# A change to a kernel

A Trainium2 kernel in raw Bass for eight cores. Each change is traced through the code before it is run; then its result is given, and at the end why.

## The inputs

From the reference program:

~~~python
kernel_name = 'mk_recurrent_d1_jaxref_2048_9c1908'
def setup_inputs(seed: int = 0):
    np.random.seed(seed)
    _w = jnp.asarray
    def _L0_attn_setup():
        import jax, jax.numpy as jnp
        import numpy as np
        B, T, FEATS, HEAD = (2, 2048, 2048, 16)
        DIM_HEAD = FEATS // HEAD
        EPS = float(jnp.finfo(jnp.float32).eps)
        def _rms_norm(u, g):
            return u * jax.lax.rsqrt(jnp.mean(u * u, axis=-1, keepdims=True) + EPS) * g
        key = jax.random.key(seed)
        kx, kw = jax.random.split(key)
        x = jax.random.normal(kx, (B, T, FEATS), dtype=jnp.float32)
        W = jax.random.normal(kw, (FEATS, FEATS), dtype=jnp.float32) / np.sqrt(FEATS)
        g1 = jnp.ones((DIM_HEAD,), dtype=jnp.float32)
        g2 = jnp.ones((DIM_HEAD,), dtype=jnp.float32)
        g3 = jnp.ones((DIM_HEAD,), dtype=jnp.float32)
        return {'x': x, 'W': W, 'g1': g1, 'g2': g2, 'g3': g3}
    _L0_attn_in = _L0_attn_setup()
    def _L0_ffn_setup():
        import jax, jax.numpy as jnp
        import numpy as np
        HIDDEN = 2048
        INTER = 8192
        B, S = (4, 1024)
        def _qmatmul(x, w_int8, scale):
            y = jnp.einsum('bsh,ho->bso', x, w_int8.astype(x.dtype))
            return y * scale
        key = jax.random.key(seed)
        ks = jax.random.split(key, 7)
        x = jax.random.normal(ks[0], (B, S, HIDDEN), dtype=jnp.float32)
        w_gate = jax.random.randint(ks[1], (HIDDEN, INTER), -128, 128, dtype=jnp.int32).astype(jnp.int8)
        w_up = jax.random.randint(ks[2], (HIDDEN, INTER), -128, 128, dtype=jnp.int32).astype(jnp.int8)
        w_down = jax.random.randint(ks[3], (INTER, HIDDEN), -128, 128, dtype=jnp.int32).astype(jnp.int8)
        s_gate = jax.random.uniform(ks[4], (INTER,), dtype=jnp.float32) * 0.02 + 0.001
        s_up = jax.random.uniform(ks[5], (INTER,), dtype=jnp.float32) * 0.02 + 0.001
        s_down = jax.random.uniform(ks[6], (HIDDEN,), dtype=jnp.float32) * 0.02 + 0.001
        return {'x': x, 'w_gate': w_gate, 'w_up': w_up, 'w_down': w_down, 's_gate': s_gate, 's_up': s_up, 's_down': s_down}
    _L0_ffn_in = _L0_ffn_setup()
    _d = {
        "L0_attn_x": _L0_attn_in["x"],
        "L0_attn_W": _L0_attn_in["W"],
        "L0_attn_g1": _L0_attn_in["g1"],
        "L0_attn_g2": _L0_attn_in["g2"],
        "L0_attn_g3": _L0_attn_in["g3"],
        "L0_ffn_w_gate": _L0_ffn_in["w_gate"],
        "L0_ffn_w_up": _L0_ffn_in["w_up"],
        "L0_ffn_w_down": _L0_ffn_in["w_down"],
        "L0_ffn_s_gate": _L0_ffn_in["s_gate"],
        "L0_ffn_s_up": _L0_ffn_in["s_up"],
        "L0_ffn_s_down": _L0_ffn_in["s_down"],
    }
    _x0 = _d["L0_attn_x"]
    _d["L0_attn_x"] = jax.random.normal(jax.random.fold_in(jax.random.key(seed), 1), (4, 2048, 2048), dtype=_x0.dtype)
    del _x0
    return _d
~~~

## The kernel

This version passes the check below. Parts that the changes do not touch are left out, as marked.

~~~python
import numpy as np
import ml_dtypes
import concourse.bass as bass
import concourse.mybir as mybir
from concourse.bass_utils import run_bass_kernel_spmd
from contextlib import ExitStack
F32 = mybir.dt.float32
BF16 = mybir.dt.bfloat16
I8 = mybir.dt.int8
AF = mybir.ActivationFunctionType
AX = mybir.AxisListType
ALU = mybir.AluOpType
KB = 1024
NTB = 16
NH = 16
NT = 2048
NC = 2048
ITOT = 8192
SEMAPHORES = (
    "ident_in", "small_in", "consts_set", "gq_set",
    "x_in0", "x_in1", "x_in2", "x_in3", "x_hi0", "x_hi1", "x_hi2", "x_hi3", "xT_in0", "xT_in1",
    "first_in0", "first_in1", "first_in2", "first_gate", "first_up", "first_tanh", "first_gated", "first_fused",
    "ln_part", "ln_mean", "ln_set", "ln_rstd", "xn_half", "xn_set", "xn_turned", "xnT_set", "xnT_copied",
    "w_done", "w_sq", "w_red", "w_rs", "rn_set",
    "shift_max", "shift_set",
    "rnT_in0", "rnT_in1", "rnTq_set", "att_done", "exp_done",
    "cs_done", "cs_kept", "cs_copied", "s_all", "rs_set", "sel_set", "f_high", "f_set", "f_turned", "frow_set", "f_spread", "fbc_set", "z_set", "y_done", "y_set",
    "early_gate", "early_up", "early_tanh", "early_gated", "early_fused",
    "s_done", "s_staged", "s_out0", "s_out1",
    "sd_in", "gu_done", "silu_set", "fuse_set",
    "dn_group", "dn_done", "dn_scaled", "dn_silu", "dn_gated", "dn_out",
)
def build():
    nc = bass.Bass("TRN2", target_bir_lowering=False)
    x_in = nc.dram_tensor("x_in", [NT, NC], F32, kind="ExternalInput")
    wt_in = nc.dram_tensor("wt_in", [NC, NC], F32, kind="ExternalInput")
    ws_in = nc.dram_tensor("ws_in", [NC, NC], F32, kind="ExternalInput")
    g1_in = nc.dram_tensor("g1_in", [128, 1], F32, kind="ExternalInput")
    g2_in = nc.dram_tensor("g2_in", [128, 1], F32, kind="ExternalInput")
    g3_in = nc.dram_tensor("g3_in", [128, 1], F32, kind="ExternalInput")
    wgu_in = nc.dram_tensor("wgu_in", [64, 128, 2, 16, 128], I8, kind="ExternalInput")
    wd_in = nc.dram_tensor("wd_in", [64, 128, 4, 512], I8, kind="ExternalInput")
    sg_in = nc.dram_tensor("sg_in", [128, 64], F32, kind="ExternalInput")
    su_in = nc.dram_tensor("su_in", [128, 64], F32, kind="ExternalInput")
    sd_in = nc.dram_tensor("sd_in", [1, NC], F32, kind="ExternalInput")
    id_in = nc.dram_tensor("id_in", [128, 128], BF16, kind="ExternalInput")
    out_hbm = nc.dram_tensor("out", [1024, NC], F32, kind="ExternalOutput")
    s_dram = nc.dram_tensor("s_dram", [1024, NC], BF16, kind="Internal")
    base = (nc.sbuf_base + 31) & ~31
    def sb(name, shape, dtype, off):
        return nc.alloc_sbuf_tensor_at(name, shape, dtype, offset=base + off)
    xnT_lo = sb("xnT_lo", [128, 16, 1024], BF16, 0)
    rn = sb("rn", [128, 16, 2048], BF16, 32 * KB)
    whT = sb("whT", [128, 16, 2048], BF16, 96 * KB)
    E = sb("E", [128, 24, 1024], BF16, 96 * KB)
    fuse_a = sb("fuse_a", [128, 4, 1024], BF16, 192 * KB)
    fuse_b = sb("fuse_b", [128, 2, 1024], BF16, 202 * KB + 864)
    XS = sb("XS", [128, 2560], BF16, 202 * KB + 864)
    fuse_c = sb("fuse_c", [128, 2, 1024], BF16, 156 * KB)
    fuse_d = sb("fuse_d", [128, 56, 1024], BF16, 32 * KB)
    fuse_e = sb("fuse_e", [128, 1024], BF16, 150 * KB)
    wgu_first = [sb(f"wgu_first{i}", [128, 2, 16, 128], BF16, o * KB)
                 for i, o in enumerate((80, 88, 72))]
    wgu = [sb(f"wgu{i}", [128, 2, 16, 128], BF16, 160 * KB + i * 8 * KB) for i in range(4)]
    wdb = [sb(f"wdb{i}", [128, 4, 512], BF16, 160 * KB + i * 4 * KB) for i in range(8)]
    silu_t = [sb(f"silu_t{i}", [128, 512], F32, 144 * KB + 2 * KB * i) for i in range(2)]
    sd_bc = sb("sd_bc", [128, 2048], F32, 0)
    xr_t = [sb(f"xr_t{i}", [128, 512], F32, 8 * KB + i * 2 * KB) for i in range(4)]
    s_sb = [sb(f"s_sb{i}", [128, 512], BF16, 16 * KB + i * KB) for i in range(4)]
    dsc = [sb(f"dsc{i}", [128, 512], F32, 20 * KB + i * 2 * KB) for i in range(2)]
    dsl = [sb(f"dsl{i}", [128, 512], F32, 24 * KB + i * 2 * KB) for i in range(2)]
    outs_t = [sb(f"outs_t{i}", [128, 512], F32, o * KB) for i, o in enumerate((28, 30, 144, 146))]
    x_t = [sb(f"x_t{i}", [128, 2048], F32, o)
           for i, o in enumerate((160 * KB, 168 * KB, 192 * KB, 32 * KB))]
    xn_t = [sb(f"xn_t{i}", [128, 2048], BF16, 176 * KB + i * 4 * KB) for i in range(2)]
    xnT_t = [sb(f"xnT_t{i}", [128, 16, 128], BF16, 184 * KB + i * 4 * KB) for i in range(2)]
    rnT = [sb(f"rnT{i}", [128, 16, 128], BF16, 160 * KB + i * 4 * KB) for i in range(2)]
    rnTq = [sb(f"rnTq{i}", [128, 16, 128], BF16, 168 * KB + i * 4 * KB) for i in range(2)]
    f_bc = sb("f_bc", [128, 1024], F32, 144 * KB)
    sel = sb("sel", [16, 8, 128], BF16, 148 * KB)
    early_e = sb("early_e", [128, 512], F32, 152 * KB)
    early_g = sb("early_g", [128, 512], F32, 154 * KB)
    ws = [sb(f"ws{i}", [128, 2048], BF16, o * KB) for i, o in enumerate(
        (160, 164, 168, 172, 128, 132, 136, 140, 104))]
    w_sq = [sb(f"w_sq{i}", [128, 512], F32, 203 * KB + i * 2 * KB) for i in range(2)]
    s_stage = [sb(f"s_stage{i}", [128, 2048], BF16, 96 * KB + i * 4 * KB) for i in range(2)]
    sml = 200 * KB
    gv = sb("gv", [128, 4], F32, sml + 64)
    ln_part = [sb(f"ln_part{i}", [128, 4, 6], F32, sml + 640 + 128 * i) for i in range(2)]
    ln_mv = [sb(f"ln_mv{i}", [128, 2], F32, sml + 96 + 32 * i) for i in range(2)]
    ln_sb = [sb(f"ln_sb{i}", [128, 2], F32, sml + 160 + 448 * i) for i in range(2)]
    S1 = [sb(f"S1_{i}", [128, 16], F32, sml + 192 + 64 * i) for i in range(2)]
    S2 = [sb(f"S2_{i}", [128, 16], F32, sml + 320 + 64 * i) for i in range(2)]
    Sc = sb("Sc", [128, 16], F32, sml + 448)
    rS = [sb(f"rS{i}", [128, 16], F32, sml + o) for i, o in enumerate((512, 2432))]
    f_hl = sb("f_hl", [128, 16], BF16, sml + 2304)
    shift = sb("shift", [128, 2], F32, sml + 576)
    ones_c = sb("ones_c", [128, 1], BF16, sml)
    eps = sb("eps", [128, 2], F32, sml + 32)
    rmsS = [sb(f"rmsS{i}", [128, 4], F32, sml + 896 + 32 * i) for i in range(2)]
    rsv = [sb(f"rsv{i}", [128, 8], F32, sml + 960 + 32 * i) for i in range(2)]
    sgv = sb("sgv", [128, 64], F32, sml + 1024)
    suv = sb("suv", [128, 64], F32, sml + 1280)
    ident = sb("ident", [128, 128], BF16, sml + 1536)
    gr1 = sb("gr1", [128, 128], F32, sml + 1792)
    hsg = sb("hsg", [128, 16], F32, sml + 2816)
    hgu = sb("hgu", [128, 16], F32, sml + 2560)
    frow = sb("frow", [16, 128], BF16, sml + 1792)
    gr2 = sb("gr2", [128, 128], F32, sml + 2304)
    with ExitStack() as ctx:
        PS = ctx.enter_context(nc.psum_tensor("PS", [128, 4096], F32))
        sem = {n: ctx.enter_context(nc.semaphore(n)) for n in SEMAPHORES}
        x_ld = [sem["x_in0"], sem["x_in1"], sem["x_in2"], sem["x_in3"]]
        x_hi = [sem["x_hi0"], sem["x_hi1"], sem["x_hi2"], sem["x_hi3"]]
        xT_ld = [sem["xT_in0"], sem["xT_in1"]]
        wt_ld = [ctx.enter_context(nc.semaphore(f"wt_in{i}")) for i in range(8)]
        ws_ld = [ctx.enter_context(nc.semaphore(f"ws_in{i}")) for i in range(16)]
        wgu_ld = [ctx.enter_context(nc.semaphore(f"wgu_in{i}")) for i in range(4)]
        wd_ld = [ctx.enter_context(nc.semaphore(f"wd_in{i}")) for i in range(8)]
        xr_ld = [ctx.enter_context(nc.semaphore(f"xr_in{i}")) for i in range(4)]
        sb_ld = [ctx.enter_context(nc.semaphore(f"sb_in{i}")) for i in range(4)]
        o_st = [ctx.enter_context(nc.semaphore(f"out_st{i}")) for i in range(4)]
        rnT_ld = [sem["rnT_in0"], sem["rnT_in1"]]
        s_st = [sem["s_out0"], sem["s_out1"]]
        block = ctx.enter_context(nc.Block())
        UNITS = ([(tb, q) for q in range(4) for tb in range(4)]
                 + [(tb, q) for tb in range(4, 14) for q in range(4)]
                 + [(14, 0), (14, 1), (15, 0), (15, 1), (14, 2), (14, 3), (15, 2), (15, 3)])
        def unit_bank(i):
            return 512 * ((i + 2) % 6)
        def x_place(tb):
            return tb if tb < 4 else tb % 2
        def x_landed(tb):
            return 16 if tb < 4 else 16 * ((tb - 4) // 2 + 2)
        def last_unit(tb):
            return max(i for i, (tile, q) in enumerate(UNITS) if tile == tb)
        def turn_bank(tb, grp):
            return (2 + 4 * (tb == 1) + grp) % 8
        SLOTS = 24
        def row_block(row):
            return (row + 8) % 16
        def slot_of(s):
            if s < 16:
                return 8 + s // 2, 8 * (s % 2)
            return s - 16, 0
        def column_blocks(s):
            rb, first = slot_of(s)
            if not first:
                return (0, 4)
            return (12, 8) if rb < 12 else (12,)
        def e_slot(h, row):
            return (16 * h + row) % 24
        def first_bank(b, up):
            return 512 * ((6, 0, 4)[b] + up)
        EARLY = 19
        Y_SLOT = (8, 9, 10, 11, 12, 13, 14, 15, 16, 17, 19, 20, 22, 23)
        FILL = (1, 1, 3, 1, 3, 3, 3, 3, 2, 2, 2, 2, 1, 1, 1, 1, 1, 1, 0, 0, 0, 0, 0, 0)
        FILL_0 = (8,) * 2 + (3, 3, 2) * 4 + (2,) * 4 + (1,) * 4 + (2,) * 2
        SUMS = {17: (8, 9, 10, 11), 18: (0, 1), 19: (2,), 20: (3, 4), 21: (5,), 22: (6, 7)}
        def unit_in(h):
            return h + 1
        def U(e):
            return (1, 3, 5)[e] if e < 3 else e + 3
        LATE = EARLY + 3
        def wgu_place(blk):
            return 2 + blk % 2 if blk < 11 else blk % 4
        def wgu_loads(blk):
            return sum(wgu_place(b) == wgu_place(blk) for b in range(blk + 1))
        def fuse_at(blk):
            if blk < 4:
                return fuse_a[:, blk, :]
            if blk < 6:
                return fuse_c[:, blk - 4, :]
            if blk == 10:
                return fuse_e[:, :]
            if blk == 63:
                return fuse_b[:, 0, :]
            return fuse_d[:, {6: 5, 7: 7, 8: 1, 9: 3, 11: 0, 12: 2, 13: 4, 14: 6}.get(blk, blk - 7), :]
        def early_bank(e):
            return 512 * {0: 6, 17: 0}.get(e, 4)
        def late_bank(u):
            return 1024 * ((u - LATE) % 4)
        def down_bank(rt):
            return 512 * ((rt + 4) % 8)
        WS_ORDER = tuple(range(2, 15)) + (1, 15, 0)
        def ws_half(fc, half):
            if fc == 1:
                return fuse_b[:, half, :]
            if 2 <= fc < 7 or fc == 15:
                return rn[:, 2 * min(fc, 7) + half, 1024:2048]
            return ws[fc - 7 if fc else 8][:, 1024 * half:1024 * (half + 1)]
        @block.tensor
        def pe(t):
            t.wait_ge(sem["ident_in"], 16)
            def turn_xn(tb, grp):
# ... lines 196 to 202 left out
                for kk in range(4):
                    k = grp * 4 + kk
                    mm = t.matmul(
                        PS[:, ofs + kk * 128:ofs + (kk + 1) * 128],
                        xn_t[tb % 2][:, 128 * k:128 * (k + 1)], ident[:, :],
                        start=True, stop=True)
                mm.then_inc(sem["xn_turned"], 1)
# ... lines 210 to 276 left out
            def y_matmul(h, m):
                row, n = divmod(m, 2)
                if n == 0:
                    t.wait_ge(sem["z_set"], 16 * h + row + 1)
                if m == 0:
                    t.wait_ge(sem["fbc_set"], h + 1)
                mm = t.matmul(PS[:, 3072 + 512 * n:3584 + 512 * n],
                              rn[:, h, 128 * row_block(row):128 * (row_block(row) + 1)],
                              E[:, e_slot(h, row), 512 * n:512 * (n + 1)],
                              start=(row == 0), stop=(row == 15))
                if m == 31:
                    mm.then_inc(sem["y_done"], 1)
            def early_matmul(e, m):
# ... lines 290 to 304 left out
                elif m == 16:
                    if 2 <= e <= 16:
                        t.wait_ge(sem["frow_set"], e - 1)
                    elif e == 18:
                        t.wait_ge(sem["frow_set"], NH)
                mm = t.matmul(PS[:, pofs:pofs + 512], wgu[wgu_place(blk)][:, up, k, :],
                              xnT_lo[:, k, 512 * half:512 * (half + 1)],
                              start=(k == 0), stop=(k == 15))
# ... lines 313 to 316 left out
            def y_row(h, row):
                for n in range(2):
                    y_matmul(h, 2 * row + n)
            def turn_f(h):
                t.wait_ge(sem["f_set"], h + 1)
                t.wait_ge(sem["early_fused"], h + 2)
                t.matmul(PS[0:16, 2560:2688], f_hl[:, :], ident[:, :],
                         start=True, stop=True).then_inc(sem["f_turned"], 1)
            def spread_f(h):
                t.wait_ge(sem["frow_set"], h + 1)
                if h >= 1:
                    t.wait_ge(sem["y_set"], h)
                else:
                    t.wait_ge(sem["sel_set"], 1)
                for jb in range(8):
                    mm = t.matmul(PS[:, 3072 + 128 * jb:3072 + 128 * (jb + 1)], sel[:, jb, :],
                                  frow[:, :], start=True, stop=True)
                mm.then_inc(sem["f_spread"], 1)
# ... lines 335 to 407 left out
                        if 2 <= fc <= 11:
                            y_row(NH - 1, 4 + fc)
                        t.wait_ge(ws_ld[fc], 32)
                    lhsT = rn[:, fc, 128 * tb:128 * (tb + 1)]
                    for n in range(4):
                        mm = t.matmul(
                            PS[:, pofs + 512 * n:pofs + 512 * (n + 1)],
                            lhsT, ws_half(fc, n // 2)[:, 512 * (n % 2):512 * (n % 2 + 1)],
                            start=(fc == WS_ORDER[0]), stop=(fc == 0))
                    if fc == 0:
                        mm.then_inc(sem["s_done"], 1)
            for u in range(LATE, 128):
                blk, half = divmod(u, 2)
                pg = late_bank(u)
                w = wgu[wgu_place(blk)]
                if half == 0:
                    t.wait_ge(wgu_ld[wgu_place(blk)], 16 * wgu_loads(blk))
                if u == LATE:
                    t.wait_ge(sem["s_staged"], 7)
                elif u == LATE + 2:
                    t.wait_ge(sem["s_staged"], 8)
                elif u >= LATE + 4:
                    t.wait_ge(sem["fuse_set"], u - LATE - 3)
                for k in range(16):
                    t.matmul(PS[:, pg:pg + 512], w[:, 0, k, :],
                             xnT_lo[:, k, 512 * half:512 * (half + 1)],
                             start=(k == 0), stop=(k == 15))
                for k in range(16):
                    mm = t.matmul(PS[:, pg + 512:pg + 1024], w[:, 1, k, :],
                                  xnT_lo[:, k, 512 * half:512 * (half + 1)],
                                  start=(k == 0), stop=(k == 15))
                mm.then_inc(sem["gu_done"], 1)
            for oc in range(4):
                for q in range(12):
                    grp = 16 * oc + q
                    t.wait_ge(wd_ld[grp % 8], 16 * (grp // 8 + 1))
                    for rt in range(8):
                        if grp == 0:
                            t.wait_ge(sem["fuse_set"], 125 - LATE + rt // 2)
                        elif q == 0:
                            t.wait_ge(sem["dn_scaled"], 8 * (oc - 1) + rt + 1)
                        for u in range(4):
                            mm = t.matmul(PS[:, down_bank(rt):down_bank(rt) + 512],
                                          fuse_at(4 * q + u)[:, 128 * rt:128 * (rt + 1)],
                                          wdb[grp % 8][:, u, :],
                                          start=(q == 0 and u == 0), stop=False)
                        if rt == 7:
                            mm.then_inc(sem["dn_group"], 1)
                for rt in range(8):
                    for q in range(12, 16):
                        grp = 16 * oc + q
                        if rt == 0:
                            t.wait_ge(wd_ld[grp % 8], 16 * (grp // 8 + 1))
                            if grp == 15:
                                t.wait_ge(sem["fuse_set"], 128 - LATE)
                        for u in range(4):
                            mm = t.matmul(PS[:, down_bank(rt):down_bank(rt) + 512],
                                          fuse_at(4 * q + u)[:, 128 * rt:128 * (rt + 1)],
                                          wdb[grp % 8][:, u, :],
                                          start=False, stop=(q == 15 and u == 3))
                        if q == 15:
                            mm.then_inc(sem["dn_done"], 1)
                        elif rt == 7:
                            mm.then_inc(sem["dn_group"], 1)
        @block.vector
        def dve(v):
            def gains():
                v.wait_ge(sem["small_in"], 112)
                v.tensor_mul(gv[:, 2:3], gv[:, 0:1], gv[:, 1:2]).then_inc(sem["gq_set"], 1)
                v.wait_ge(sem["gq_set"], 1)
                v.tensor_scalar_mul(gv[:, 2:3], gv[:, 2:3], 0.08838834764831843).then_inc(sem["gq_set"], 1)
                v.tensor_mul(gr1[:, :], gr1[:, :], gr2[:, :]).then_inc(sem["shift_max"], 1)
                v.wait_ge(sem["shift_max"], 1)
                v.tensor_scalar_mul(gr2[:, :], gr1[:, :], -1.0).then_inc(sem["shift_max"], 1)
                v.wait_ge(sem["shift_max"], 2)
                v.tensor_tensor(gr1[:, :], gr1[:, :], gr2[:, :], ALU.max).then_inc(sem["shift_max"], 1)
                v.wait_ge(sem["shift_max"], 3)
                v.reduce_max(shift[:, 0:1], gr1[:, :], axis=AX.X).then_inc(sem["shift_max"], 1)
                v.wait_ge(sem["shift_max"], 4)
                v.tensor_scalar(shift[:, 0:1], shift[:, 0:1], -(128.0 ** 0.5), 64.0,
                                ALU.mult, ALU.add).then_inc(sem["shift_set"], 1)
                v.wait_ge(sem["shift_set"], 1)
                v.tensor_scalar_min(shift[:, 1:2], shift[:, 0:1], 0.0).then_inc(sem["shift_set"], 1)
                v.tensor_scalar_mul(hsg[:, :], sgv[:, 0:16], 0.5).then_inc(sem["gq_set"], 1)
                v.wait_ge(sem["gq_set"], 3)
                v.tensor_mul(hgu[:, :], hsg[:, :], suv[:, 0:16]).then_inc(sem["gq_set"], 1)
            def stats(tb):
                for c in range(4):
                    if c == 0:
                        v.wait_ge(x_ld[x_place(tb)], x_landed(tb))
                    elif tb < 4 and c == 2:
                        v.wait_ge(x_hi[tb], 16)
                    v.bn_stats(ln_part[tb % 2][:, c, :],
                               x_t[x_place(tb)][:, 512 * c:512 * (c + 1)]).then_inc(sem["ln_part"], 1)
                v.wait_ge(sem["ln_part"], 4 * tb + 4)
                if tb >= 2:
                    v.wait_ge(sem["xn_set"], tb - 1)
                v.bn_aggr(ln_mv[tb % 2][:, :], ln_part[tb % 2][:, :, :]).then_inc(sem["ln_mean"], 1)
                v.wait_ge(sem["ln_mean"], tb + 1)
                v.tensor_scalar_mul(ln_mv[tb % 2][:, 0:1], ln_mv[tb % 2][:, 0:1],
                                    -1.0).then_inc(sem["ln_set"], 1)
            def copy_xnT(tb, grp):
                ofs = 512 * turn_bank(tb, grp)
                v.wait_ge(sem["xn_turned"], 4 * tb + grp + 1)
                v.tensor_copy(xnT_lo[:, 4 * grp:4 * (grp + 1), 128 * tb:128 * (tb + 1)],
                              PS[:, ofs:ofs + 512]).then_inc(sem["xnT_set"], 1)
            def first_gate(b):
                ofs = first_bank(b, 0)
                v.wait_ge(sem["first_tanh"], b + 1)
                if b:
                    v.wait_ge(sem["first_fused"], b)
                v.scalar_tensor_tensor(
                    w_sq[1][:, :], w_sq[0][:, :], 1.0, PS[:, ofs:ofs + 512],
                    ALU.add, ALU.mult).then_inc(sem["first_gated"], 1)
            def first_product(b):
                ofs = first_bank(b, 1)
                v.wait_ge(sem["first_gated"], b + 1)
                v.wait_ge(sem["first_up"], b + 1)
                v.scalar_tensor_tensor(
                    fuse_at(b)[:, 0:512], PS[:, ofs:ofs + 512],
                    hgu[:, b:b + 1], w_sq[1][:, :],
                    ALU.mult, ALU.mult).then_inc(sem["first_fused"], 1)
            def sums(i):
                v.wait_ge(sem["w_sq"], i + 1)
                v.reduce_sum(rmsS[i % 2][:, :],
                             bass.AP(w_sq[i % 2], 0, [[512, 128], [128, 4], [1, 128]]),
                             axis=AX.X).then_inc(sem["w_red"], 1)
            def norm(i):
                tb, q = UNITS[i]
                v.wait_ge(sem["w_rs"], 2 * i + 2)
                v.tensor_tensor(
                    bass.AP(rn, 4 * q * 2048 + tb * 128, [[32768, 128], [2048, 4], [1, 128]]),
                    bass.AP(PS, unit_bank(i), [[4096, 128], [128, 4], [1, 128]]),
                    bass.AP(rsv[i % 2], 0, [[8, 128], [1, 4], [0, 128]]),
                    ALU.mult).then_inc(sem["rn_set"], 1)
            for tb in range(2):
# ... lines 544 to 558 left out
            def turned_and_scaled(h):
                v.wait_ge(rnT_ld[h % 2], 16 * (h // 2 + 1))
                v.tensor_scalar_mul(rnTq[h % 2][:, :, :], rnT[h % 2][:, :, :],
                                    gv[:, 2:3]).then_inc(sem["rnTq_set"], 1)
            def row_sums(h):
                v.wait_ge(sem["exp_done"], SLOTS * (h + 1))
# ... lines 565 to 576 left out
            def rows_of_f(h):
                v.wait_ge(sem["f_turned"], h + 1)
                if h >= 1:
                    v.wait_ge(sem["f_spread"], h)
                v.tensor_copy(frow[:, :], PS[0:16, 2560:2688]).then_inc(sem["frow_set"], 1)
            def keep_f(h):
                v.wait_ge(sem["f_spread"], h + 1)
                if h >= 1:
                    v.wait_ge(sem["z_set"], 16 * h)
                v.tensor_copy(f_bc[:, :], PS[:, 3072:4096]).then_inc(sem["fbc_set"], 1)
            def scale_row(h, row):
                if row == 0:
                    v.wait_ge(sem["fbc_set"], h + 1)
                rb = row_block(row)
                v.scalar_tensor_tensor(
                    E[:, e_slot(h, row), :], f_bc[:, :], rS[h % 2][:, rb:rb + 1],
                    E[:, e_slot(h, row), :], ALU.add, ALU.mult).then_inc(sem["z_set"], 1)
            def result(h):
                v.wait_ge(sem["y_done"], h + 1)
                v.tensor_scalar_mul(rn[:, h, 0:1024], PS[:, 3072:4096],
                                    gv[:, 3:4]).then_inc(sem["y_set"], 1)
            def early_gate(e):
                pofs = early_bank(e)
                v.wait_ge(sem["early_tanh"], e + 1)
                if e >= 1:
                    v.wait_ge(sem["early_fused"], e)
                v.scalar_tensor_tensor(
                    early_g[:, :], early_e[:, :], 1.0, PS[:, pofs:pofs + 512],
                    ALU.add, ALU.mult).then_inc(sem["early_gated"], 1)
            def early_product(e):
                blk, half = divmod(U(e), 2)
                pofs = early_bank(e) + 512
                v.wait_ge(sem["early_gated"], e + 1)
                v.wait_ge(sem["early_up"], e + 1)
                v.scalar_tensor_tensor(
                    fuse_at(blk)[:, 512 * half:512 * (half + 1)], PS[:, pofs:pofs + 512],
                    hgu[:, blk:blk + 1], early_g[:, :],
                    ALU.mult, ALU.mult).then_inc(sem["early_fused"], 1)
# ... lines 615 to 622 left out
            norm(63)
            v.tensor_tensor(sel[:, :, :], bass.AP(ident, 0, [[128, 16], [1, 8], [0, 128]]),
                            bass.AP(ident, 8, [[128, 16], [1, 8], [0, 128]]),
                            ALU.add).then_inc(sem["sel_set"], 1)
            for h in range(NH):
# ... lines 628 to 665 left out
                scale_row(NH - 1, row)
            for e in (17, 18):
                early_gate(e)
                early_product(e)
                for row in range(6 * (e - 17) + 2, 6 * (e - 16) + 2):
                    scale_row(NH - 1, row)
            for row in range(14, 16):
                scale_row(NH - 1, row)
            result(NH - 1)
            for tb in range(8):
                v.wait_ge(sem["s_done"], tb + 1)
                if tb >= 2:
                    v.wait_ge(s_st[tb % 2], 16 * (tb // 2))
                v.tensor_copy(s_stage[tb % 2][:, :],
                              PS[:, (tb % 2) * 2048:(tb % 2) * 2048 + 2048]).then_inc(sem["s_staged"], 1)
            for u in range(LATE, 128):
                blk, half = divmod(u, 2)
                pu = late_bank(u) + 512
                v.wait_ge(sem["gu_done"], u - LATE + 1)
                v.wait_ge(sem["silu_set"], u - LATE + 1)
                if u == 78:
                    v.wait_ge(s_st[0], 64)
                    v.wait_ge(s_st[1], 64)
                v.scalar_tensor_tensor(
                    fuse_at(blk)[:, 512 * half:512 * (half + 1)], PS[:, pu:pu + 512],
                    suv[:, blk:blk + 1], silu_t[u % 2][:, :],
                    ALU.mult, ALU.mult).then_inc(sem["fuse_set"], 1)
            v.wait_ge(sem["sd_in"], 16)
            def span(i):
                return (0, 512) if i < 31 else (256 * (i - 31), 256 * (i - 30))
            def scale_bank(i):
                oc, rt = divmod(min(i, 31), 8)
                a, b = span(i)
                v.wait_ge(sem["dn_done"], min(i, 31) + 1)
                if i >= 2:
                    v.wait_ge(sem["dn_out"], i - 1)
                v.tensor_tensor(dsc[i % 2][:, a:b], PS[:, down_bank(rt) + a:down_bank(rt) + b],
                                sd_bc[:, 512 * oc + a:512 * oc + b],
                                ALU.mult).then_inc(sem["dn_scaled"], 1)
            def gate_and_add(i):
                t4 = min(i, 31) % 4
                a, b = span(i)
                v.wait_ge(sem["dn_silu"], i + 1)
                v.wait_ge(sb_ld[t4], 16 * (min(i, 31) // 4 + 1))
                v.tensor_tensor(dsc[i % 2][:, a:b], dsl[i % 2][:, a:b], s_sb[t4][:, a:b],
                                ALU.mult).then_inc(sem["dn_gated"], 1)
                v.wait_ge(xr_ld[t4], 16 * (min(i, 31) // 4 + 1))
                if i >= 4:
                    v.wait_ge(o_st[t4], 16 * (min(i, 31) // 4))
                v.wait_ge(sem["dn_gated"], i + 1)
                v.tensor_tensor(outs_t[t4][:, a:b], dsc[i % 2][:, a:b], xr_t[t4][:, a:b],
                                ALU.add).then_inc(sem["dn_out"], 1)
            scale_bank(0)
            for i in range(33):
                if i == 31:
                    scale_bank(32)
                elif i < 30 and i % 8 != 7:
                    scale_bank(i + 1)
                gate_and_add(i)
                if i == 30 or i < 30 and i % 8 == 7:
                    scale_bank(i + 1)
        @block.scalar
        def act(s):
            s.dma_start(out=ident[:, :], in_=id_in.ap()).then_inc(sem["ident_in"], 16)
            for tb in range(4):
                s.dma_start(out=x_t[tb][:, 1024:2048],
                            in_=x_in[128 * tb:128 * (tb + 1), 1024:2048]).then_inc(x_hi[tb], 16)
            s.dma_start(out=gv[:, 0:1], in_=g1_in.ap()).then_inc(sem["small_in"], 16)
            s.dma_start(out=gv[:, 1:2], in_=g2_in.ap()).then_inc(sem["small_in"], 16)
            s.dma_start(out=gv[:, 3:4], in_=g3_in.ap()).then_inc(sem["small_in"], 16)
            s.dma_start(out=gr1[:, :], in_=bass.AP(g1_in, 0, [[0, 128], [1, 128]])).then_inc(sem["small_in"], 16)
            s.dma_start(out=gr2[:, :], in_=bass.AP(g2_in, 0, [[0, 128], [1, 128]])).then_inc(sem["small_in"], 16)
            s.dma_start(out=sgv[:, :], in_=sg_in.ap()).then_inc(sem["small_in"], 16)
            s.dma_start(out=suv[:, :], in_=su_in.ap()).then_inc(sem["small_in"], 16)
            s.wait_ge(sem["consts_set"], 3)
            s.activation(rsv[0][:, 4:5], eps[:, 0:1], AF.Ln, bias=0.0, scale=1.0)
            def normalize(tb):
                mv, sc = ln_mv[tb % 2], ln_sb[tb % 2]
                s.wait_ge(sem["ln_set"], tb + 1)
                s.activation(sc[:, 0:1], mv[:, 1:2], AF.Ln, bias=eps[:, 0:1],
                             scale=1.0).then_inc(sem["ln_rstd"], 1)
                s.wait_ge(sem["ln_rstd"], 3 * tb + 1)
                s.activation(sc[:, 0:1], sc[:, 0:1], AF.Exp, bias=0.0,
                             scale=-0.5).then_inc(sem["ln_rstd"], 1)
                s.wait_ge(sem["ln_rstd"], 3 * tb + 2)
                s.activation(sc[:, 1:2], mv[:, 0:1], AF.Identity, bias=0.0,
                             scale=sc[:, 0:1]).then_inc(sem["ln_rstd"], 1)
                s.wait_ge(sem["ln_rstd"], 3 * tb + 3)
                if 2 <= tb < 6:
                    s.wait_ge(sem["xn_turned"], 4 * (tb - 1))
                elif tb >= 6:
                    s.wait_ge(xT_ld[tb % 2], 16 * ((tb - 6) // 2 + 1))
                if tb in (1, 3):
                    s.activation(xn_t[tb % 2][:, 0:1024], x_t[tb][:, 0:1024], AF.Identity,
                                 bias=sc[:, 1:2], scale=sc[:, 0:1]).then_inc(sem["xn_half"], 1)
                    s.activation(xn_t[tb % 2][:, 1024:2048], x_t[tb][:, 1024:2048], AF.Identity,
                                 bias=sc[:, 1:2], scale=sc[:, 0:1]).then_inc(sem["xn_set"], 1)
                else:
                    s.activation(xn_t[tb % 2][:, :], x_t[x_place(tb)][:, :], AF.Identity,
                                 bias=sc[:, 1:2], scale=sc[:, 0:1]).then_inc(sem["xn_set"], 1)
            def root(i):
                s.wait_ge(sem["w_red"], i + 1)
                if i >= 2:
                    s.wait_ge(sem["rn_set"], i - 1)
                s.activation(rsv[i % 2][:, 0:4], rmsS[i % 2][:, :], AF.Ln, bias=eps[:, 1:2],
                             scale=1.0).then_inc(sem["w_rs"], 1)
                s.wait_ge(sem["w_rs"], 2 * i + 1)
                s.activation(rsv[i % 2][:, 0:4], rsv[i % 2][:, 0:4], AF.Exp, bias=0.0,
                             scale=-0.5).then_inc(sem["w_rs"], 1)
            def copy_xnT(tb, grp):
                ofs = 512 * turn_bank(tb, grp)
                s.wait_ge(sem["xn_turned"], 4 * tb + grp + 1)
                s.copy(xnT_lo[:, 4 * grp:4 * (grp + 1), 128 * tb:128 * (tb + 1)],
                       PS[:, ofs:ofs + 512]).then_inc(sem["xnT_copied"], 1)
            for tb in range(2):
                normalize(tb)
            for grp in range(2, 4):
                copy_xnT(1, grp)
            for tb in range(2, 4):
                normalize(tb)
            for grp in range(2):
                copy_xnT(3, grp)
            s.wait_ge(sem["gq_set"], 4)
            for b in range(3):
                ofs = first_bank(b, 0)
                s.wait_ge(sem["first_gate"], b + 1)
                if b:
                    s.wait_ge(sem["first_gated"], b)
                s.activation(w_sq[0][:, :], PS[:, ofs:ofs + 512], AF.Tanh, bias=0.0,
                             scale=hsg[:, b:b + 1]).then_inc(sem["first_tanh"], 1)
            for i in range(64):
                pofs = unit_bank(i)
                s.wait_ge(sem["w_done"], i + 1)
                if i >= 2:
                    s.wait_ge(sem["w_red"], i - 1)
                else:
                    s.wait_ge(sem["first_fused"], 3)
                s.activation(w_sq[i % 2][:, :], PS[:, pofs:pofs + 512], AF.Square,
                             bias=0.0, scale=128.0 ** -0.5).then_inc(sem["w_sq"], 1)
                if i >= 1:
                    root(i - 1)
# ... lines 807 to 809 left out
            def early_tanh(e):
                blk, pofs = U(e) // 2, early_bank(e)
                s.wait_ge(sem["early_gate"], e + 1)
                if e >= 1:
                    s.wait_ge(sem["early_gated"], e)
                s.activation(early_e[:, :], PS[:, pofs:pofs + 512], AF.Tanh, bias=0.0,
                             scale=hsg[:, blk:blk + 1]).then_inc(sem["early_tanh"], 1)
# ... lines 817 to 842 left out
            for u in range(LATE, 128):
# ... lines 844 to 848 left out
                s.activation(silu_t[u % 2][:, :], PS[:, pg:pg + 512], AF.Silu,
                             bias=0.0, scale=sgv[:, blk:blk + 1]).then_inc(sem["silu_set"], 1)
            for i in range(33):
                a, b = (0, 512) if i < 31 else (256 * (i - 31), 256 * (i - 30))
# ... lines 853 to 858 left out
        def sp_queue(y):
            def load_x(tb):
                y.dma_start(out=x_t[x_place(tb)][:, :],
                            in_=x_in[128 * tb:128 * (tb + 1), :]).then_inc(x_ld[x_place(tb)], 16)
# ... lines 863 to 880 left out
            def turn(h):
                y.dma_start_transpose(
                    out=rnT[h % 2][:, :, :], in_=rn[:, h, :]).then_inc(rnT_ld[h % 2], 16)
# ... lines 884 to 895 left out
            y.dma_start(out=sd_bc[:, :],
                        in_=bass.AP(sd_in, 0, [[0, 128], [1, 2048]])).then_inc(sem["sd_in"], 16)
            def load_x_and_s(i):
                oc, rt = divmod(i, 8)
                y.dma_start(out=xr_t[i % 4][:, :],
                            in_=x_in[128 * rt:128 * (rt + 1),
                                     512 * oc:512 * (oc + 1)]).then_inc(xr_ld[i % 4], 16)
                y.dma_start(out=s_sb[i % 4][:, :],
                            in_=s_dram[128 * rt:128 * (rt + 1),
                                       512 * oc:512 * (oc + 1)]).then_inc(sb_ld[i % 4], 16)
# ... lines 906 to 918 left out
        def pool(g):
# ... lines 920 to 923 left out
            g.dma_start(out=wgu_first[0][:, :, :, :],
                        in_=wgu_in[0, :, :, :, :]).then_inc(sem["first_in0"], 16)
            g.wait_ge(x_hi[1], 16)
            g.dma_start(out=wgu_first[1][:, :, :, :],
                        in_=wgu_in[1, :, :, :, :]).then_inc(sem["first_in1"], 16)
            g.dma_start(out=wgu_first[2][:, :, :, :],
                        in_=wgu_in[2, :, :, :, :]).then_inc(sem["first_in2"], 16)
            g.wait_ge(x_hi[2], 16)
            for i in range(8):
# ... lines 933 to 935 left out
                g.dma_start(out=whT[:, 8 * kh:8 * kh + 8, 512 * q:512 * (q + 1)],
                            in_=wt_in[1024 * kh:1024 * (kh + 1),
                                      512 * q:512 * (q + 1)].rearrange(
                                "(k p) c -> p k c", k=8)).then_inc(wt_ld[i], 16)
            def load_wgu(blk):
                if blk >= 2:
                    g.wait_ge(wgu_ld[wgu_place(blk)], 16 * (wgu_loads(blk) - 1))
                g.dma_start(out=wgu[wgu_place(blk)][:, :, :, :],
                            in_=wgu_in[blk, :, :, :, :]).then_inc(wgu_ld[wgu_place(blk)], 16)
            def load_ws(fc):
                for half in range(2):
                    g.dma_start(out=ws_half(fc, half),
                                in_=ws_in[128 * fc:128 * (fc + 1),
                                          1024 * half:1024 * (half + 1)]).then_inc(ws_ld[fc], 16)
            g.wait_ge(xT_ld[1], 96)
# ... lines 951 to 955 left out
            for i in range(7):
                g.wait_ge(sem["early_up"], 2 * i + 1 if i else 2)
                load_wgu(i + 3)
                g.wait_ge(sem["y_set"], 2 * i + 2)
                if i >= 2:
                    load_ws(i)
            g.wait_ge(sem["early_up"], 15)
            load_wgu(10)
            g.wait_ge(sem["att_done"], SLOTS * (NH - 1))
            load_ws(7)
            load_ws(9)
            g.wait_ge(sem["early_up"], 17)
            load_wgu(11)
            g.wait_ge(sem["att_done"], SLOTS * NH)
            load_ws(8)
            load_ws(10)
            g.wait_ge(sem["cs_done"], NH)
            load_ws(1)
            g.wait_ge(sem["y_done"], NH - 1)
            for fc in range(11, 15):
                load_ws(fc)
            g.wait_ge(sem["y_done"], NH)
            load_ws(15)
            load_ws(0)
            g.wait_ge(sem["s_done"], 8)
            for blk in range(12, 64):
                if blk >= 15:
                    g.wait_ge(sem["gu_done"], 2 * (blk - 14))
                load_wgu(blk)
            for grp in range(64):
                if grp < 8:
                    g.wait_ge(sem["gu_done"], 2 * (50 + grp // 2))
                else:
                    seen = grp - 7
                    g.wait_ge(sem["dn_group"], seen - seen // 16)
                    if seen % 16 == 0:
                        g.wait_ge(sem["dn_done"], seen // 2)
                    g.wait_ge(wd_ld[grp % 8], 16 * (grp // 8))
                g.dma_start(out=wdb[grp % 8][:, :, :],
                            in_=wd_in[grp, :, :, :]).then_inc(wd_ld[grp % 8], 16)
    return nc
_NC_CACHE = {}
def _get_nc():
    if "nc" not in _NC_CACHE:
        _NC_CACHE["nc"] = build()
    return _NC_CACHE["nc"]
def kernel(L0_attn_x, L0_attn_W, L0_attn_g1, L0_attn_g2, L0_attn_g3,
           L0_ffn_w_gate, L0_ffn_w_up, L0_ffn_w_down,
           L0_ffn_s_gate, L0_ffn_s_up, L0_ffn_s_down):
    x = np.ascontiguousarray(np.asarray(L0_attn_x, dtype=np.float32))
    W = np.ascontiguousarray(np.asarray(L0_attn_W, dtype=np.float32))
    g1 = np.asarray(L0_attn_g1, np.float32).reshape(128, 1)
    g2 = np.asarray(L0_attn_g2, np.float32).reshape(128, 1)
    g3 = np.asarray(L0_attn_g3, np.float32).reshape(128, 1)
    wg = np.asarray(L0_ffn_w_gate, np.int8)
    wu = np.asarray(L0_ffn_w_up, np.int8)
    wd = np.asarray(L0_ffn_w_down, np.int8)
    sg = np.asarray(L0_ffn_s_gate, np.float32)
    su = np.asarray(L0_ffn_s_up, np.float32)
    sd = np.asarray(L0_ffn_s_down, np.float32).reshape(1, 2048)
    wt = np.ascontiguousarray(W.T)
    wgu = np.ascontiguousarray(
        np.stack([wg, wu]).reshape(2, 16, 128, 64, 128).transpose(3, 2, 0, 1, 4))
    wd4 = np.ascontiguousarray(
        wd.reshape(16, 4, 128, 4, 512).transpose(3, 0, 2, 1, 4).reshape(64, 128, 4, 512))
    sgv = np.ascontiguousarray(sg.reshape(64, 128).T)
    suv = np.ascontiguousarray(su.reshape(64, 128).T)
    ident = np.eye(128).astype(ml_dtypes.bfloat16)
    common = {
        "wt_in": wt, "ws_in": W, "g1_in": g1, "g2_in": g2, "g3_in": g3,
        "wgu_in": wgu, "wd_in": wd4, "sg_in": sgv, "su_in": suv,
        "sd_in": sd, "id_in": ident,
    }
    in_maps = []
    for c in range(8):
        b, g = c // 2, c % 2
        if g == 0:
            xc = x[b]
        else:
            xc = np.ascontiguousarray(np.concatenate([x[b][1024:], x[b][:1024]], axis=0))
        in_maps.append(dict(common, x_in=xc))
    nc = _get_nc()
    res = run_bass_kernel_spmd(nc, in_maps, core_ids=list(range(8)))
    out = np.empty((4, 2048, 2048), np.float32)
    for c in range(8):
        b, g = c // 2, c % 2
        out[b, 1024 * g:1024 * (g + 1), :] = res.results[c]["out"]
    return out
~~~

## The check

Each version is built for the chip and then run in the instruction-level simulator with its race detector on. The run must end, and the outputs must be finite and agree with the reference within bounds. A version can fail by a data race, a semaphore race, a deadlock, NaN or inf, wrong values, a read of memory that it has not written, or a refusal by the build. The simulator fills memory that was never written with NaN and refuses most reads of bytes that still belong to an earlier tile.

## Change 1, to the kernel above

~~~diff
--- before.py
+++ after.py
@@ -35,13 +35,10 @@
     x_in = nc.dram_tensor("x_in", [NT, NC], F32, kind="ExternalInput")
     wt_in = nc.dram_tensor("wt_in", [NC, NC], F32, kind="ExternalInput")
     ws_in = nc.dram_tensor("ws_in", [NC, NC], F32, kind="ExternalInput")
-    g1_in = nc.dram_tensor("g1_in", [128, 1], F32, kind="ExternalInput")
-    g2_in = nc.dram_tensor("g2_in", [128, 1], F32, kind="ExternalInput")
-    g3_in = nc.dram_tensor("g3_in", [128, 1], F32, kind="ExternalInput")
+    gs_in = nc.dram_tensor("gs_in", [128, 132], F32, kind="ExternalInput")
+    gr_in = nc.dram_tensor("gr_in", [1, 256], F32, kind="ExternalInput")
     wgu_in = nc.dram_tensor("wgu_in", [64, 128, 2, 16, 128], I8, kind="ExternalInput")
     wd_in = nc.dram_tensor("wd_in", [64, 128, 4, 512], I8, kind="ExternalInput")
-    sg_in = nc.dram_tensor("sg_in", [128, 64], F32, kind="ExternalInput")
-    su_in = nc.dram_tensor("su_in", [128, 64], F32, kind="ExternalInput")
     sd_in = nc.dram_tensor("sd_in", [1, NC], F32, kind="ExternalInput")
     id_in = nc.dram_tensor("id_in", [128, 128], BF16, kind="ExternalInput")
     out_hbm = nc.dram_tensor("out", [1024, NC], F32, kind="ExternalOutput")
@@ -85,7 +82,8 @@
     w_sq = [sb(f"w_sq{i}", [128, 512], F32, 203 * KB + i * 2 * KB) for i in range(2)]
     s_stage = [sb(f"s_stage{i}", [128, 2048], BF16, 96 * KB + i * 4 * KB) for i in range(2)]
     sml = 200 * KB
-    gv = sb("gv", [128, 4], F32, sml + 64)
+    gs = sb("gs", [128, 132], F32, sml + 1024)
+    gv = sb("gv", [128, 4], F32, sml + 1536)
     ln_part = [sb(f"ln_part{i}", [128, 4, 6], F32, sml + 640 + 128 * i) for i in range(2)]
     ln_mv = [sb(f"ln_mv{i}", [128, 2], F32, sml + 96 + 32 * i) for i in range(2)]
     ln_sb = [sb(f"ln_sb{i}", [128, 2], F32, sml + 160 + 448 * i) for i in range(2)]
@@ -101,12 +99,13 @@
     rsv = [sb(f"rsv{i}", [128, 8], F32, sml + 960 + 32 * i) for i in range(2)]
     sgv = sb("sgv", [128, 64], F32, sml + 1024)
     suv = sb("suv", [128, 64], F32, sml + 1280)
-    ident = sb("ident", [128, 128], BF16, sml + 1536)
-    gr1 = sb("gr1", [128, 128], F32, sml + 1792)
+    ident = sb("ident", [128, 128], BF16, sml + 2048)
+    gr = sb("gr", [128, 256], F32, 203 * KB)
+    gr1 = sb("gr1", [128, 128], F32, 203 * KB)
     hsg = sb("hsg", [128, 16], F32, sml + 2816)
     hgu = sb("hgu", [128, 16], F32, sml + 2560)
     frow = sb("frow", [16, 128], BF16, sml + 1792)
-    gr2 = sb("gr2", [128, 128], F32, sml + 2304)
+    gr2 = sb("gr2", [128, 128], F32, 203 * KB + 512)
     with ExitStack() as ctx:
         PS = ctx.enter_context(nc.psum_tensor("PS", [128, 4096], F32))
         sem = {n: ctx.enter_context(nc.semaphore(n)) for n in SEMAPHORES}
@@ -472,7 +471,7 @@
         @block.vector
         def dve(v):
             def gains():
-                v.wait_ge(sem["small_in"], 112)
+                v.wait_ge(sem["small_in"], 32)
                 v.tensor_mul(gv[:, 2:3], gv[:, 0:1], gv[:, 1:2]).then_inc(sem["gq_set"], 1)
                 v.wait_ge(sem["gq_set"], 1)
                 v.tensor_scalar_mul(gv[:, 2:3], gv[:, 2:3], 0.08838834764831843).then_inc(sem["gq_set"], 1)
@@ -730,13 +729,8 @@
             for tb in range(4):
                 s.dma_start(out=x_t[tb][:, 1024:2048],
                             in_=x_in[128 * tb:128 * (tb + 1), 1024:2048]).then_inc(x_hi[tb], 16)
-            s.dma_start(out=gv[:, 0:1], in_=g1_in.ap()).then_inc(sem["small_in"], 16)
-            s.dma_start(out=gv[:, 1:2], in_=g2_in.ap()).then_inc(sem["small_in"], 16)
-            s.dma_start(out=gv[:, 3:4], in_=g3_in.ap()).then_inc(sem["small_in"], 16)
-            s.dma_start(out=gr1[:, :], in_=bass.AP(g1_in, 0, [[0, 128], [1, 128]])).then_inc(sem["small_in"], 16)
-            s.dma_start(out=gr2[:, :], in_=bass.AP(g2_in, 0, [[0, 128], [1, 128]])).then_inc(sem["small_in"], 16)
-            s.dma_start(out=sgv[:, :], in_=sg_in.ap()).then_inc(sem["small_in"], 16)
-            s.dma_start(out=suv[:, :], in_=su_in.ap()).then_inc(sem["small_in"], 16)
+            s.dma_start(out=gs[:, :], in_=gs_in.ap()).then_inc(sem["small_in"], 16)
+            s.dma_start(out=gr[:, :], in_=bass.AP(gr_in, 0, [[0, 128], [1, 256]])).then_inc(sem["small_in"], 16)
             s.wait_ge(sem["consts_set"], 3)
             s.activation(rsv[0][:, 4:5], eps[:, 0:1], AF.Ln, bias=0.0, scale=1.0)
             def normalize(tb):
@@ -1020,10 +1014,12 @@
         wd.reshape(16, 4, 128, 4, 512).transpose(3, 0, 2, 1, 4).reshape(64, 128, 4, 512))
     sgv = np.ascontiguousarray(sg.reshape(64, 128).T)
     suv = np.ascontiguousarray(su.reshape(64, 128).T)
+    gs = np.ascontiguousarray(np.concatenate([sgv, suv, g1, g2, g3, g3], axis=1))
+    gr = np.ascontiguousarray(np.concatenate([g1, g2]).reshape(1, 256))
     ident = np.eye(128).astype(ml_dtypes.bfloat16)
     common = {
-        "wt_in": wt, "ws_in": W, "g1_in": g1, "g2_in": g2, "g3_in": g3,
-        "wgu_in": wgu, "wd_in": wd4, "sg_in": sgv, "su_in": suv,
+        "wt_in": wt, "ws_in": W, "gs_in": gs, "gr_in": gr,
+        "wgu_in": wgu, "wd_in": wd4,
         "sd_in": sd, "id_in": ident,
     }
     in_maps = []
~~~

### Trace

1. The hunks, in order.
- DRAM inputs: `g1_in`, `g2_in`, `g3_in` give way to `gs_in` [128,132] and `gr_in` [1,256]; `sg_in` and `su_in` go.
- SBUF: new `gs` [128,132] F32 at `sml + 1024`; `gv` moves from `sml + 64` to `sml + 1536`.
- SBUF: `ident` moves to `sml + 2048`; new `gr` [128,256] F32 at `203 * KB`; `gr1` and `gr2` move to `203 * KB` and `203 * KB + 512`.
- `gains`: the wait on `small_in` drops from 112 to 32.
- `act`: seven DMAs become two, into `gs` and `gr`.
- Host: `gs` is `[sgv, suv, g1, g2, g3, g3]`, `gr` is `[g1, g2]`.

2. Does `gs` line up with the names that read it? A row is 132 × 4 = 528 bytes, `sml + 1024` to `sml + 1552`.
- Columns 0–63 fill 1024–1280, which is `sgv`.
- Columns 64–127 fill 1280–1536, which is `suv`.
- Columns 128–131 fill 1536–1552, which is the new `gv`: `gv[:, 0]` = g1, `gv[:, 1]` = g2, `gv[:, 2]` = g3, `gv[:, 3]` = g3.

Column 2 is overwritten by `v.tensor_mul(gv[:, 2:3], gv[:, 0:1], gv[:, 1:2])` after the `small_in` wait, and `result` reads `gv[:, 3:4]` = g3 as before. On the host, six arrays of 128 rows give 64 + 64 + 4 = 132 columns. The bytes match.

3. Does `gr` line up? The source `[[0, 128], [1, 256]]` repeats one row of 256 on all partitions. The Trainium skill, "DMA: Bandwidth & Descriptors", allows a repeating source and forbids only a destination that names an element twice; `gr[:, :]` names each once. Bytes 0–512 of the row are g1 (`gr1`), bytes 512–1024 are g2 (`gr2`). Both sides are F32, so no cast is asked of the ACT queue.

4. The count on `small_in`. Two DMAs add 16 each, so 32 is the full total, as 7 × 16 = 112 was. The same page states that only the full count means all data landed; no subset of increments reaches 32. The other readers of the small data follow this wait: ACT has `s.wait_ge(sem["gq_set"], 4)` before its first Tanh, and `gq_set` reaches 4 only at the end of `gains`, so the late read of `sgv` by the Silu is covered too.

5. Is the new place of `ident` free? [128,128] BF16 is 256 bytes a row: `sml + 2048` to `sml + 2304`. Neighbours are `frow` at 1792–2048 and `f_hl` at 2304–2336, with `rS[1]` at 2432. The old `gr1` covered 1792–2304 and has moved away. `fuse_a` ends at 192 KB + 8 KB = `sml`. `XS` and `fuse_b` start at 202 KB + 864 = `sml + 2912`. Nothing overlaps `ident`. Its DMA and `t.wait_ge(sem["ident_in"], 16)` are unchanged, and the offset is a multiple of 32. The new `gv` sits in the first 16 bytes that `ident` gave up.

6. What shares bytes with `gr`? 203 KB = 207872, and `gr` ends at 208896.
- `w_sq[0]` covers 207872–209920, so `gr` is its first half.
- `XS` covers 207712–212832 and `fuse_b` 207712–211808; both contain `gr`.
- `w_sq[1]` starts at 209920, outside.

No byte beyond the old allocation is used, so no space sum is needed.

7. Is the first write of `w_sq[0]` ordered after the last use of `gr1` and `gr2`? The first write is `s.activation(w_sq[0][:, :], PS[...], AF.Tanh, ...)` for b = 0, behind `s.wait_ge(sem["gq_set"], 4)`. The increments of `gq_set` in `gains` run: 1 and 2 for `gv[:, 2:3]`, 3 for `hsg`, 4 for `hgu`. Between 2 and 3 stands the `gr` chain:
- `gr1 = gr1 * gr2`, `shift_max` 1, waited.
- `gr2 = -gr1`, `shift_max` 2, waited.
- `gr1 = max(gr1, gr2)`, `shift_max` 3, waited; this is the last read of `gr2` and the last write of `gr1`.
- `v.reduce_max(shift[:, 0:1], gr1[:, :], ...)`, `shift_max` 4, then `v.wait_ge(sem["shift_max"], 4)`.

That last wait holds the Vector engine until the final read of `gr1` has completed, and the instructions that raise `gq_set` to 3 and 4 come after it. So the Tanh write follows every access to `gr` by completion, and the DMA into `gr` precedes all of them through `small_in` 32.

8. The other writers of those bytes. `first_gate` reads `w_sq[0]` after `first_tanh`, downstream of step 7. The Square writes wait for `first_fused` 3 or `w_red`. `fuse_b` is written by `load_ws(1)` after `g.wait_ge(sem["cs_done"], NH)` and by block 63 of the late loop, both at the far end of chains that pass through the Tanh. No printed line uses `XS`; the lines that would are left out. `XS` also overlaps `w_sq[0]` and `w_sq[1]`, which are live from the first Tanh through unit 63, and nothing printed puts it ahead of them.

9. Is anything in those bytes before the `gr` DMA? The DMA is issued on the ACT queue with no wait before it. The tiles loaded at the start are `ident` and `gs`, which end by `sml + 2304`, `x_t[0..3]` at 160, 168, 192–200 and 32 KB, `wgu_first` at 72–96 KB and `whT` at 96–160 KB. None reaches 203 KB. The constants that `consts_set` announces are set in lines of pool that are left out; the printed candidates `ones_c` and `eps` lie at `sml` to `sml + 40`.

10. Who writes each moved read under its own name? No one: the DMAs write `gs` and `gr`, while `gains` reads `gv`, `gr1`, `gr2`, `sgv`, `suv`, separate tensors placed on the same bytes by `alloc_sbuf_tensor_at`. The check refuses most reads of bytes that still belong to an earlier tile. First reads under another name:
- `v.tensor_mul(gv[:, 2:3], gv[:, 0:1], gv[:, 1:2])` reads bytes 1536–1544, last written as `gs`.
- `v.tensor_mul(gr1[:, :], gr1[:, :], gr2[:, :])` reads bytes last written as `gr`.
- `sgv[:, 0:16]` and `suv[:, 0:16]` likewise.

In the old code each of these names had its own DMA. The printed aliases of the passing kernel all write before they read under one name: `E` over `whT`, `wdb` over `wgu`, `frow` over the old `gr1`, `ws_half` used on both the load and the matmul. After the change, five tensors are read with no write under their name, `sgv` and `suv` never written at all. The bytes belong to `gs` and `gr` when the reads happen, which is the case the check names.

11. Removed waits and neighbours. The seven DMAs carried no waits. The two new ones sit between the `x_hi` loads and `s.wait_ge(sem["consts_set"], 3)` and touch neither. No code still names `g1_in`, `sg_in` or `su_in` in the printed lines.

12. Weighing. Offsets, values, the semaphore total and the reuse of `w_sq[0]` all close, so a race, a hang or wrong values are not expected. The fault of step 10 does not depend on the schedule: the first instruction of `gains` reads `gv[:, 0:2]` from bytes owned by `gs`. It is met as soon as `gains` runs, before any reuse of 203 KB. The forecast is a refused read; should the simulator track only whether bytes were written, the version passes.

Verdict before the run: it reads memory that it has not written, or goes out of bounds (chance of passing: 27 in 100).

### Result

The version read memory that it had not written, or went out of bounds.

~~~text
RuntimeError: Attempt to read data for sbuf tensor gv_117 (id: 80) accessed memory that's potentially conflicting with
  - gs_116 (line 48, 
~~~

## Trying a fix

Step 10 found this: `gv_117` (id 80) is its `gv`, and `gs_116`, whose entry is cut after "line 48,", its `gs`. The repair makes `gv`, `sgv` and `suv` slices of `gs`, and mends the same slip in `gr1` and `gr2` over `gr`.

~~~diff
--- before.py
+++ after.py
@@ -84,5 +84,5 @@
     sml = 200 * KB
     gs = sb("gs", [128, 132], F32, sml + 1024)
-    gv = sb("gv", [128, 4], F32, sml + 1536)
+    gv = gs[:, 128:132]
     ln_part = [sb(f"ln_part{i}", [128, 4, 6], F32, sml + 640 + 128 * i) for i in range(2)]
     ln_mv = [sb(f"ln_mv{i}", [128, 2], F32, sml + 96 + 32 * i) for i in range(2)]
@@ -98,13 +98,13 @@
     rmsS = [sb(f"rmsS{i}", [128, 4], F32, sml + 896 + 32 * i) for i in range(2)]
     rsv = [sb(f"rsv{i}", [128, 8], F32, sml + 960 + 32 * i) for i in range(2)]
-    sgv = sb("sgv", [128, 64], F32, sml + 1024)
-    suv = sb("suv", [128, 64], F32, sml + 1280)
+    sgv = gs[:, 0:64]
+    suv = gs[:, 64:128]
     ident = sb("ident", [128, 128], BF16, sml + 2048)
     gr = sb("gr", [128, 256], F32, 203 * KB)
-    gr1 = sb("gr1", [128, 128], F32, 203 * KB)
+    gr1 = gr[:, 0:128]
     hsg = sb("hsg", [128, 16], F32, sml + 2816)
     hgu = sb("hgu", [128, 16], F32, sml + 2560)
     frow = sb("frow", [16, 128], BF16, sml + 1792)
-    gr2 = sb("gr2", [128, 128], F32, 203 * KB + 512)
+    gr2 = gr[:, 128:256]
     with ExitStack() as ctx:
         PS = ctx.enter_context(nc.psum_tensor("PS", [128, 4096], F32))
~~~

Every printed read now goes through the tensor its DMA wrote, at unchanged bytes, and both DMAs and the count of 32 stay. Slicing a slice is already used on the result of `ws_half`. `gr` hands its bytes to `w_sq[0]` only after `gq_set` 4. What remains open is a left-out line that needs one of the five names as a full tensor, or an early use of `XS`; both look unlikely. Chance of passing: 90 in 100.

The patched version passed the check.

The pass confirms that slices of `gs` and `gr` satisfy the check with both merged DMAs kept. It does not separate the `gr1` and `gr2` edits from the others, nor show a difference on a chip, where it was not run. Addresses, values and waits are the same as before the patch, so it only quiets the check. It adds no order and gives nothing up. The forecast's view of left-out lines was a guess.

## Why change 1 failed

The rule comes from the check and the message: bytes are read through the tensor that last wrote them. Before the change, each of the five names was the destination of its own DMA, such as `s.dma_start(out=sgv[:, :], in_=sg_in.ap())`.

By the code only the checker objects: the addresses coincide and `v.wait_ge(sem["small_in"], 32)` is the full count of both DMAs. The failing version on a chip: not run.

The trace in hindsight. Step 10 decided it, and step 12 put that read first.

The result settles the closing doubt of step 12: the simulator tracks which tensor owns the bytes, not only whether they were written. The reads of `gr1`, `gr2`, `sgv` and `suv` under their own names were not reached in the failing run; the patched version has none of them as separate tensors. Its pass with the same offsets and waits agrees, in the simulator only, with steps 5 to 9. Steps 8 and 9 rested on left-out lines for `XS` and `consts_set`.

To carry over. When several small loads are merged into one DMA, check that each reader uses a slice of the tensor that the DMA writes; this simulator refuses most reads through a second tensor allocated on the same bytes when that tensor was not the last to write them, even where the addresses and waits are right.
